# A change to a kernel

A Trainium2 kernel in raw Bass. Each change is traced through the code before it is run; then its result is given, and at the end why.

## The inputs

From the reference program:

~~~python
kernel_name = 'mk_xattn_seq_d4_seqx_r8_592f67'
~~~

The reference program's inputs, by name, type and shape:

~~~text
x: float32 [32, 64, 256]
ctx_2048: float32 [32, 64, 256]
mask_BxS2_ik0: int32 [32, 64]
mask_BxS2_bf1: bool [32, 64]
L0_xattn_ln1_scale: float32 [256]
L0_xattn_ln1_offset: float32 [256]
L0_xattn_wq1: float32 [256, 2048]
L0_xattn_bq1: float32 [2048]
L0_xattn_wk1: float32 [256, 2048]
L0_xattn_bk1: float32 [2048]
L0_xattn_wv1: float32 [256, 2048]
L0_xattn_bv1: float32 [2048]
L0_xattn_wo1: float32 [2048, 256]
L0_xattn_bo1: float32 [256]
L0_xattn_bias_k1: float32 [1, 1, 16, 128]
L0_xattn_bias_v1: float32 [1, 1, 16, 128]
L0_xattn_ln2_scale: float32 [256]
L0_xattn_ln2_offset: float32 [256]
L0_xattn_wq2: float32 [256, 2048]
L0_xattn_bq2: float32 [2048]
L0_xattn_wk2: float32 [256, 2048]
L0_xattn_bk2: float32 [2048]
L0_xattn_wv2: float32 [256, 2048]
L0_xattn_bv2: float32 [2048]
L0_xattn_wo2: float32 [2048, 256]
L0_xattn_bo2: float32 [256]
L0_xattn_bias_k2: float32 [1, 1, 16, 128]
L0_xattn_bias_v2: float32 [1, 1, 16, 128]
L0_xattn_ln_mlp_scale: float32 [256]
L0_xattn_ln_mlp_offset: float32 [256]
L0_xattn_w_fc1: float32 [256, 1024]
L0_xattn_b_fc1: float32 [1024]
L0_xattn_w_fc2: float32 [1024, 256]
L0_xattn_b_fc2: float32 [256]
L1_xattn_q_w: float32 [256, 256]
L1_xattn_q_b: float32 [256]
L1_xattn_kv_w: float32 [256, 512]
L1_xattn_kv_b: float32 [512]
L1_xattn_out_w: float32 [256, 256]
L1_xattn_out_b: float32 [256]
L1_xattn_postnorm_w: float32 [256]
L1_xattn_mlp_w1: float32 [256, 1024]
L1_xattn_mlp_b1: float32 [1024]
L1_xattn_mlp_w2: float32 [1024, 256]
L1_xattn_mlp_b2: float32 [256]
L2_xattn_ln1_w: float32 [256]
L2_xattn_ln1_b: float32 [256]
L2_xattn_q_w: float32 [256, 256]
L2_xattn_q_b: float32 [256]
L2_xattn_k_w: float32 [256, 256]
L2_xattn_k_b: float32 [256]
L2_xattn_v_w: float32 [256, 256]
L2_xattn_v_b: float32 [256]
L2_xattn_cproj_w: float32 [256, 256]
L2_xattn_cproj_b: float32 [256]
L2_xattn_ln2_w: float32 [256]
L2_xattn_ln2_b: float32 [256]
L2_xattn_fc_w: float32 [256, 1024]
L2_xattn_fc_b: float32 [1024]
L2_xattn_proj_w: float32 [1024, 256]
L2_xattn_proj_b: float32 [256]
L3_xattn_Wg: float32 [32, 64]
L3_xattn_bg: float32 [32]
L3_xattn_Wtheta: float32 [32, 64]
L3_xattn_btheta: float32 [32]
L3_xattn_Wphi: float32 [32, 64]
L3_xattn_bphi: float32 [32]
L3_xattn_Wz: float32 [64, 32]
L3_xattn_bz: float32 [64]
L3_xattn_gamma: float32 [64]
L3_xattn_beta: float32 [64]
~~~

## The kernel

This version passes the check below. Parts that the changes do not touch are left out, as marked.

~~~python
import math
from contextlib import ExitStack
import numpy as np
import concourse.bass as bass
from concourse import mybir
from concourse.alu_op_type import AluOpType as ALU
F32 = mybir.dt.float32
F32R = mybir.dt.float32r
I32 = mybir.dt.int32
U8 = mybir.dt.uint8
BF16 = mybir.dt.bfloat16
ACT = mybir.ActivationFunctionType
AX = mybir.AxisListType
P = 128
NB, SEQ, D = 32, 64, 256
TOK = NB * SEQ
TILES = TOK // P
KT = D // P
FF = 4 * D
FT = FF // P
CH = 512
NCH = TOK // CH
# ... lines 23 to 27 left out
NHP = H0 // 2
UPP = 2 * NCH
# ... lines 30 to 61 left out
def build(nc, wpack, ctxT, ctx_tok, x_in, mask1, mask2, cols_in, rows_in, vb_in, out, spill):
    ctx = ExitStack()
    with ctx:
        def sb(name, cols, dt=F32):
            return ctx.enter_context(nc.sbuf_tensor(name, [P, cols], dt))
        def semaphore(name):
            return ctx.enter_context(nc.semaphore(name))
# ... lines 69 to 77 left out
        def cut(t, k):
            return t.rearrange("p (k n) -> p k n", k=k)
# ... lines 80 to 91 left out
        split_arena = sb("split_arena", 4096, F32R)
# ... lines 93 to 96 left out
        ps = ctx.enter_context(nc.psum_tensor("ps", [P, 8, 512], F32))
# ... lines 98 to 104 left out
        def col(name, j=0, n=1):
            a = COLS[name][0] + j
            return cols[:, a:a + n]
        def row(name):
            return rows[:, ROWS.index(name), :]
        ident = col("ident", 0, P)
        s_cols, s_rows, s_ctx, s_raw, s_vb, s_mask, s_spill, s_back, s_out = (
            semaphore("s_" + s) for s in "cols rows ctx raw vb mask spill back out".split())
# ... lines 113 to 116 left out
        def split3(e, dst, lhs, rhs, start, stop):
            for n, (a, b) in enumerate(((0, 0), (0, 1), (1, 0))):
                last = e.matmul(dst, lhs[a], rhs[b], start=start and n == 0, stop=stop and n == 2,
                                skip_group_check=True)
# ... lines 121 to 155 left out
        def piece_act(e, n, nth, k):
            a = slice(k * PACK // F_PIECES, (k + 1) * PACK // F_PIECES)
            e.wait_ge(s_raw, n * 16 + 16)
            e.activation(W[n % 2][0][:, a], raw[:, a], ACT.Copy).then_inc(f_hi.sem, 1)
        def piece_dve(e, n, nth, k):
            a = slice(k * PACK // F_PIECES, (k + 1) * PACK // F_PIECES)
            e.wait_ge(f_hi.sem, f_hi.at(nth * F_PIECES + k))
            e.tensor_tensor(W[n % 2][1][:, a], raw[:, a], W[n % 2][0][:, a].bitcast(F32), ALU.subtract).then_inc(f_lo.sem, 1)
            if k == F_PIECES - 1:
                e.wait_ge(f_lo.sem, piece(nth, k))
                e.wait_ge(w_lo.sem, w_lo.at(n - 1))
                e.sem_inc(w_lo.sem, 1)
        def piece(nth, k):
            return f_lo.at((nth - 4) * F_PIECES + k)
        def split_dve(e, n, b, nth, pair=False):
# ... lines 171 to 200 left out
        def context_act(e):
            e.wait_ge(s_ctx, 16)
            for k in range(KT):
                e.activation(cT[0][:, k, :], ctxraw[:, k, :], ACT.Copy).then_inc(c_hi.sem, 1)
# ... lines 205 to 220 left out
        class Parts:
            def __init__(self, pe, act, dve, pool):
                self.pe, self.act, self.dve, self.pool = pe, act, dve, pool
        class Norm:
# ... lines 225 to 234 left out
            def split(self, e, c, l=0):
                e.wait_ge(self.s["lo"].sem, self.s["lo"].at(l * (NCH * KT) + c * KT + (KT - 1)))
            def dve(self, e, c, l=0):
                self.dve_stats(e, c, l)
                self.dve_x(e, c, l)
# ... lines 240 to 283 left out
            def dve_lo(self, e, c, l=0):
                for k in range(KT):
                    e.wait_ge(self.s["hi"].sem, self.s["hi"].at((l * NCH + c) * KT + k))
                    e.tensor_tensor(hT[1][:, k, bass.ds(c * CH, CH)], tn[:, k, :],
                                                      hT[0][:, k, bass.ds(c * CH, CH)].bitcast(F32), ALU.subtract).then_inc(self.s["lo"].sem, 1)
            def pool(self, e, c, row=None, l=0):
                self.pool_pow(e, c, l)
                self.pool_row(e, c, row, l)
            def pool_pow(self, e, c, l=0):
                g = l * NCH + c
                if self.kind != "none":
                    e.wait_ge(self.s["var"].sem, self.s["var"].at(g))
                    e.tensor_tensor(r0, vare, minus_half, ALU.pow).then_inc(self.s["pow"].sem, 1)
            def pool_row(self, e, c, row, l=0):
                g = l * NCH + c
                if row is not None:
                    e.wait_ge(self.s["x"].sem, self.s["x"].at(g))
                    settled(e)
                    xs = x_sb[:, bass.ds(c * TPC, TPC), :]
                    e.tensor_tensor(xs, xs, each(row, TPC), ALU.add).then_inc(self.x_plus.sem, 1)
            def pe(self, e, c, banks, l=0):
                g = l * NCH + c
                e.wait_ge(self.s["x"].sem, self.s["x"].at(g))
                e.wait_ge(self.s["ev"].sem, self.s["ev"].at(g * KT - 1))
                for k in range(KT):
                    for j in range(TPC):
                        ins = e.transpose(ps[:, banks[k], j * P:(j + 1) * P], xn[:, j, k * P:(k + 1) * P], ident)
                    ins.then_inc(self.s["T"].sem, 1)
# ... lines 312 to 316 left out
            def act(self, e, c, banks, l=0):
                for part in range(2 * KT):
                    self.act_part(e, c, banks, part, l)
            def act_part(self, e, c, banks, part, l=0):
# ... lines 321 to 327 left out
                else:
                    e.wait_ge(s["ev"].sem, s["ev"].at(g * KT + k))
                    e.activation(hT[0][:, k, bass.ds(c * CH, CH)], tn[:, k, :], ACT.Copy).then_inc(s["hi"].sem, 1)
# ... lines 331 to 342 left out
        BQ, BK, BV, BS, BT, BO, BW = 0, 1, 2, (3, 4), 5, 6, 7
# ... lines 344 to 348 left out
        class Step:
# ... lines 350 to 356 left out
            def pack(self, w):
                n = self.l * NHP + w
                return w_lo.at(n if self.i is None else self.i * 2 + n)
        def pe_step(e, z):
            t = z.t
            if z.live(0):
# ... lines 363 to 365 left out
                e.wait_ge(A["kb"].sem, z.at(A["kb"], 0))
# ... lines 367 to 372 left out
            if z.i is None and t in NORM_STEP:
                e.wait_ge(A["pt"].sem, z.at(A["pt"], -2))
                norm0.pe(e, NORM_STEP[t], NB0_HEAD, z.l)
            if z.live(1):
                u = t + 1
                w, c, hd = u // UPP, u % UPP // 2, u % 2
                if u % UPP == 0:
                    e.wait_ge(w_lo.sem, z.pack(w))
# ... lines 381 to 392 left out
            if z.live(-1):
                b = (t - 1) % 2
                e.wait_ge(A["nrm"].sem, z.at(A["nrm"], -1))
                e.wait_ge(A["pt"].sem, z.at(A["pt"], -2))
# ... lines 397 to 413 left out
            if z.live(-1):
                u = t - 1
                e.wait_ge(A["pt"].sem, z.at(A["pt"], -1))
# ... lines 417 to 438 left out
        def act_step(e, z):
# ... lines 440 to 447 left out
            if z.live(1):
                u = t + 1
                b = u % 2
                if u % UPP == 0:
                    e.wait_ge(w_lo.sem, z.pack(u // UPP))
# ... lines 453 to 456 left out
                e.activation(ks[b][:, :, 0:SEQ], cut(ps[:, BK, :], BPC), ACT.Identity, bias=head_col(u, 1)).then_inc(A["ke"].sem, 1)
            if z.live(-1):
# ... lines 459 to 463 left out
                e.activation(pts[u % 2][SEQ:P, :, SEQ:P], src[:, :, SEQ:P], ACT.Copy).then_inc(A["pt"].sem, 1)
# ... lines 465 to 470 left out
        def dve_step(e, z):
            t = z.t
            if z.live(1):
                u = t + 1
                if u % UPP == 0:
                    e.wait_ge(w_lo.sem, z.pack(u // UPP))
                e.wait_ge(A["S"].sem, z.at(A["S"], -1))
                e.tensor_copy(ks[u % 2][:, :, SEQ:KEYS0], each(head_col(u, 2), BPC)).then_inc(A["kb"].sem, 1)
# ... lines 479 to 486 left out
            if z.live(-4):
# ... lines 488 to 493 left out
                e.tensor_tensor(xs, cut(ps[:, BW, :], 2), xs, ALU.add).then_inc(A["acc"].sem, 1)
# ... lines 495 to 514 left out
        def run_units(e, step, l, head, tail):
            lead, turn, drain = 5, 2 * UPP, 4
# ... lines 517 to 523 left out
            for t in range(lead + trips * turn, UNITS + drain):
# ... lines 525 to 561 left out
        def nothing(e, t=None):
# ... lines 563 to 585 left out
        def out_row(l):
            return rows[:, bass.ds(l, 1), :].rearrange("p a d -> p (a d)")
        def pool_attend(e):
# ... lines 589 to 593 left out
            e.tensor_tensor(xs, xs, each(row("bo1"), TPC), ALU.add).then_inc(norm0.x_plus.sem, 1)
# ... lines 595 to 610 left out
            return run
        M = dict(zip("W1 W2".split(), stages("pe", 2, "m_W1 m_W2")))
        M |= zip("gel gh".split(), stages("act", 2, "m_gel m_gh"))
# ... lines 614 to 622 stand in the diff
            pack = (2 * NHP, 2 * NHP + 3, 2 * NHP + 6)[which]
            w1 = [w.rearrange("p (q k n) -> p q k n", k=KT, n=D) for w in W[pack % 2]]
            w2 = [cut(w, FT) for w in W[(pack + 1) % 2]]
            base = x_sb if residual is None else residual
# ... lines 627 to 641 left out
            def dve(e, c, first, last):
                if first and which == 0:
                    split_dve(e, pack + 1, (pack + 1) % 2, 3)
                for f in range(FT):
                    g = c * FT + f
# ... lines 647 to 652 stand in the diff
                        {"stats": n.dve_stats, "x": n.dve_x, "lo": n.dve_lo}[part](e, m, turn)
                    if last and seam is not None and f in (2, 4, 6):
                        piece_dve(e, seam, nth, f // 2 - 1)
                e.wait_ge(s["W2"].sem, s["W2"].at(c * FT + (FT - 1)))
                e.wait_ge(xr.sem, xr.at(c + x0))
                rt = base[:, bass.ds(c * TPC, TPC), :]
                e.tensor_tensor(x_sb[:, bass.ds(c * TPC, TPC), :],
                                              ps[:, 2:4, :].rearrange("p b (t d) -> p (b t) d", d=D), rt, ALU.add).then_inc(s["res"].sem, 1)
                if last and seam is not None:
                    piece_dve(e, seam, nth, F_PIECES - 1)
            @by_chunks
            def act(e, c, first, last):
                if first and which == 0:
                    split_act(e, pack + 1, (pack + 1) % 2, 3, False)
                for f in range(FT):
                    g = c * FT + f
                    e.wait_ge(s["W1"].sem, s["W1"].at(g))
                    e.wait_ge(s["gl"].sem, s["gl"].at(g - 2))
# ... lines 671 to 677 stand in the diff
                        e.wait_ge(s["W1"].sem, s["W1"].at((NCH - 1) * FT + f))
                        piece_act(e, seam, nth, f // 2)
            @by_chunks
            def pool(e, c, first, last):
# ... lines 682 to 695 stand in the diff
                    ins = split3(e, ps[:, f % 2, :], [w[:, f // 2, k, f % 2 * P:(f % 2 + 1) * P] for w in w1],
                                 [x[:, k, bass.ds(c * CH, CH)] for x in hT], k == 0, k == KT - 1)
                ins.then_inc(s["W1"].sem, 1)
            def start(e):
                norm.split(e, 0, l)
                e.wait_ge(w_lo.sem, w_lo.at(pack))
                up(e, 0, 0)
                up(e, 0, 1)
            @by_chunks
# ... lines 705 to 710 stand in the diff
                    elif not last:
                        norm.split(e, c + 1, l)
                        up(e, c + 1, 0)
                    if first and which == 0 and f == 0:
                        e.wait_ge(w_lo.sem, w_lo.at(pack + 1))
                    if first and which and f % 2 == 0:
                        e.wait_ge(f_lo.sem, piece(2 * which + 3, f // 2))
                    e.wait_ge(s["gl"].sem, s["gl"].at(c * FT + f))
                    if f == 0:
                        e.wait_ge(s["res"].sem, s["res"].at(c - 1))
                    for j in range(TPC):
                        ins = split3(e, ps[:, 2 + j // 2, j % 2 * D:(j % 2 + 1) * D],
# ... lines 723 to 728 stand in the diff
                        e.wait_ge(s["W1"].sem, s["W1"].at(NCH * FT - 1))
                        e.sem_inc(w_used.sem, 1)
                if last:
                    e.wait_ge(s["W2"].sem, s["W2"].at(NCH * FT - 1))
                    e.sem_inc(w_used.sem, 1)
            return s, start, Parts(pe, act, dve, pool)
        G = H1 // 2
# ... lines 736 to 741 stand in the diff
                self.at, self.number, self.emptied, self.ahead, self.bank = {}, {}, {}, {}, {}
                self.total = {self.ON_ACT: 0, self.ON_DVE: 0}
                self.newest = {}
# ... lines 745 to 754 stand in the diff
                        if use[0] != "norm":
                            self.number[use] = len(self.number) + 1
# ... lines 757 to 763 stand in the diff
            NU = NB // UB
            UH = HT // SEQ // UB
            NS = KT * UB
            NH = NB * SEQ // HT
            pack = 2 * NHP + 2 + 3 * (layer - 1)
# ... lines 769 to 777 stand in the diff
                arena, [2 * KT * 4 * P, G * P, 2 * G * P, 2 * 2 * 4 * D, NB // 4 * SEQ // 2, KT * HT, 2 * KT * 4 * nk] + [UB * KT * SEQ] * 2)
            raw_mask = t[:, 0:NB // 4 * SEQ].bitcast(I32) if own else arena[:, ARENA - P:].bitcast(U8)
            kv = [cut(a, KT) for a in carve(split_arena[:, 8 * D:], [KT * 4 * P] * 2)]
            qz = [cut(a, 8) for a in carve(qz, [KT * 4 * P] * 2)]
# ... lines 782 to 786 left out
            pt = cut(pt, G)
            maskb = maskb.bitcast(BF16)
            pick = carve(small[:, 72:72 + 2 * PW], [PW] * 2)
            sel32, sel, spare = small[:, 168:172], small[:, 172:174].bitcast(BF16), small[:, 174:175]
# ... lines 791 to 793 left out
            asp = [[cut(split_arena[:, (2 * r + i) * D:(2 * r + i + 1) * D], KT) for i in range(2)] for r in range(2)]
            slots = Slots()
            slots.put(-1, ("q", 0), ("kc", 0), *([("kh", 0)] if own else []))
            slots.put(0, ("v", 0, 0), ("row",), *([("v", 0, 1)] if own else [("q", 1)]))
            for u in range(NU + 2):
# ... lines 799 to 801 left out
                if own:
# ... lines 803 to 808 left out
                    if more and r in (2, 3):
                        slots.put(u, ("v", nh, r - 2))
                    if u in (2, 3):
                        slots.put(u, ("norm", norm, NCH - 1, u - 2))
# ... lines 813 to 828 stand in the diff
            def out_of(use):
                if use[0] == "norm":
                    return use[1].s["ev"].sem, use[1].s["ev"].at(use[2] * KT + use[3])
                return (A_out if use[0] in slots.ON_ACT else V_out), slots.emptied[use]
            def bank_of(use):
                return ps[:, slots.bank[use], :]
            def weights(e, k):
                e.wait_ge(f_lo.sem, piece(nth_pack - 1, k))
# ... lines 837 to 843 stand in the diff
                    use[1].pe_half(e, use[2], slots.bank[use], use[3])
                    return
                h = use[1] if use[0] != "row" else None
                if use[0] in ("q", "kc", "kh"):
# ... lines 848 to 857 left out
                elif use[0] == "v":
                    if h == 0:
                        weights(e, 2)
                    if own:
                        e.wait_ge(kv_done, h + 1)
                    for m in range(2):
                        r = use[2] * 2 + m
                        i = h * nv + r
                        for k in range(KT):
                            if own:
                                lhs = [x[:, k, r * P:(r + 1) * P] for x in kv]
                            else:
                                lhs = [x[:, k, i * P:(i + 1) * P] for x in cT]
# ... lines 871 to 878 left out
                else:
                    e.wait_ge(lo_done, 2 * h + 2 if own else h + 1)
# ... lines 881 to 883 left out
                ins.then_inc(J_in, 1)
            def pe_scores(e, u):
                h, r = u // UH, u % UH
                if r == 0:
                    e.wait_ge(q_mask, h + 1)
                    e.wait_ge(*out_of(("kh" if own else "kc", h)))
                if u == 0:
                    e.wait_ge(mask_ready, layer)
                    e.wait_ge(before.sem, before.at(NCH - 1))
# ... lines 893 to 908 left out
                ins.then_inc(S_done, 1)
            def pe_transpose(e, u):
                e.wait_ge(exp_done, u + 1)
# ... lines 912 to 963 stand in the diff
                if use[0] == "norm":
                    b = (slots.bank[use],) * KT
                    use[1].act_part(e, use[2], b, use[3])
# ... lines 967 to 969 left out
                h, bank = use[1], bank_of(use)
                e.wait_ge(J_in, number[use])
                if use[0] == "q":
                    if h:
                        e.wait_ge(q_mask, h)
                    for m in range(KT):
                        ins = e.activation(qp[:, m, :], bank[:, m * HT:(m + 1) * HT], ACT.Identity, bias=col(qb, m))
                elif use[0] == "v":
                    i = use[2]
                    if h >= 2:
                        e.wait_ge(P_done, (h - 1) * UH)
# ... lines 981 to 987 left out
                else:
                    if h >= 2:
                        e.wait_ge(S_done, (h - 1) * UH)
# ... lines 991 to 994 left out
                ins.then_inc(A_out, 1)
            def load_mask(e):
                for j in range(G // KT):
                    e.dma_start(raw_mask[PW * j:PW * j + 4, :], mask.rearrange("(i b) s -> i (b s)", i=4)).then_inc(s_mask, 16)
            def act(e):
                for use in uses_of[-1]:
                    act_use(e, use)
                e.activation(spare, col("one"), ACT.Exp)
                if own:
                    e.wait_ge(before.sem, before.at(NCH - 1))
                    e.dma_start(spill.rearrange("(t p) d -> p t d", p=P), x_sb).then_inc(s_spill, 16)
                for u in range(NU + 1):
                    if 1 <= u <= NU:
                        e.wait_ge(T_done, u)
                        if u > 1:
                            e.wait_ge(P_done, u - 1)
                        e.activation(pt, ps[:, BT[0]:BT[0] + 2, :].rearrange("p b (g n) -> p (b g) n", n=P), ACT.Copy).then_inc(p_copied, 1)
                    for use in uses_of[u][:1]:
                        act_use(e, use)
# ... lines 1014 to 1035 stand in the diff
                bank = bank_of(use)
                e.wait_ge(J_in, number[use])
                if use[0] == "row":
                    ins = e.tensor_tensor(brow, bank[:, 0:D], row(out_row), ALU.add)
                else:
                    p = use[1]
                    if p % 4 == 0:
                        e.wait_ge(x_bias, 1 + p // 4)
                    ins = e.tensor_tensor(x_sb[:, p, :], bank[:, 0:D], x_sb[:, p, :], ALU.add)
                ins.then_inc(V_out, 1)
            def dve_lo(e, w):
                p, part = (w // 2, slice(w % 2 * SEQ, (w % 2 + 1) * SEQ)) if own else (w, slice(0, P))
                e.wait_ge(hi_done, w + 1)
                e.tensor_tensor(asp[p % 2][1][:, :, part], cut(o[:, 0:KT * UB * SEQ], KT),
                                asp[p % 2][0][:, :, part].bitcast(F32), ALU.subtract).then_inc(lo_done, 1)
            def dve(e):
# ... lines 1052 to 1056 left out
                e.tensor_copy(bvs[0], col(vb, 0, KT)).then_inc(b_split, 1)
                e.wait_ge(b_split, 1)
                e.tensor_tensor(bvs[1], col(vb, 0, KT), bvs[0].bitcast(F32), ALU.subtract).then_inc(b_split, 1)
                e.wait_ge(sel_done, 1)
                e.tensor_copy(sel, sel32)
# ... lines 1062 to 1068 stand in the diff
                        cells = ps[:, 0:G // KT, 0:KT * P].rearrange("p j (g n) -> p j g n", n=nk)
                        e.wait_ge(S_done, u + 1)
                        if u:
                            e.wait_ge(sub_done, u)
                        e.tensor_reduce(mx[u % 2], cells, axis=AX.X, op=ALU.max).then_inc(max_done, 1)
                        e.wait_ge(max_done, u + 1)
                        if u >= 2:
                            e.wait_ge(T_done, u - 1)
# ... lines 1077 to 1087 stand in the diff
                        e.wait_ge(inv_done, w + 1)
                        if w:
                            e.wait_ge(lo_done, w)
                        e.tensor_tensor(o[:, 0:UB * KT * SEQ].rearrange("p (k b n) -> p b k n", b=UB, k=KT),
# ... lines 1092 to 1097 stand in the diff
                        norm.dve_x(e, NCH - 1)
                    if u == 4:
                        norm.dve_lo(e, NCH - 1)
                    step, first = (8, 9) if own else (4, 5)
                    for c in range(NCH - 1):
                        at = first + step * c
                        if u == at:
                            e.wait_ge(*out_of(("out", 4 * c + 3)))
# ... lines 1106 to 1116 stand in the diff
                ins.then_inc(v_zero, 1)
                for h in range(NH):
                    if own:
                        if h:
                            e.wait_ge(*out_of(("v", h - 1, 1)))
# ... lines 1122 to 1128 left out
                        ins.then_inc(kv_done, 1)
                    e.wait_ge(*out_of(("q", h)))
                    if h == 0:
                        e.wait_ge(before.sem, before.at(NCH - 1))
                    if h >= 2:
                        e.wait_ge(S_done, (h - 1) * UH)
# ... lines 1135 to 1137 left out
                    ins.then_inc(q_mask, 1)
                    if h == 0:
                        norm.pool_pow(e, NCH - 1)
                        e.wait_ge(*out_of(("row",)))
                        if own:
                            e.wait_ge(s_spill, 16)
                    if h % 2 == 0:
                        c = h // 2
                        e.wait_ge(norm.s["x"].sem, norm.s["x"].at(c))
                        xs = x_sb[:, c * TPC:(c + 1) * TPC, :]
                        e.tensor_tensor(xs, xs, each(brow, TPC), ALU.add).then_inc(x_bias, 1)
# ... lines 1149 to 1165 stand in the diff
        (z_c,) = (s.phase(16) for s in stages("", 0, "z_c"))
        (z_o,) = (s.phase(NCH) for s in stages("", 0, "z_o"))
        (z_p,) = (s.phase(1) for s in stages("", 0, "z_p"))
        (z_w,) = (s.phase(NCH // 2) for s in stages("", 0, "z_w"))
        s_ct = [semaphore(f"s_ct{b}") for b in range(2)]
# ... lines 1171 to 1183 left out
        def sp_context(e):
            e.wait_ge(mlp2["res"].sem, mlp2["res"].at(0))
# ... lines 1186 to 1190 left out
        def pe_tiles(e):
            e.wait_ge(mlp2["res"].sem, mlp2["res"].at(NCH - 1))
            for t in range(-1, TILES + 3):
# ... lines 1194 to 1213 left out
                if 0 <= u < TILES:
                    e.wait_ge(yT_ok, u + 1)
                    wait(e, wy_ok, u)
                    e.matmul(ps[:, 7, 0:D], col("wz", 0, P)[0:2 * CI, :], yT[u % 2][0:2 * CI, :], start=True, stop=True).then_inc(wy_done, 1)
# ... lines 1218 to 1230 left out
                if 0 <= u < TILES:
                    e.wait_ge(fT_ok, u + 1)
                    wait(e, yT_ok, u)
                    for jh in range(2):
                        for a in range(2):
                            ins = e.matmul(ps[a * CI:(a + 1) * CI, 6, 0:D], gx[u % 4][:, jh, a * CI:(a + 1) * CI],
                                           fT[:, (2 * a + jh) * D:(2 * a + jh + 1) * D], start=jh == 0, stop=jh == 1,
                                           skip_group_check=True)
                    ins.then_inc(Y_done, 1)
        def act_tiles(e):
            for t in range(TILES + 2):
                u = t - 2
                if u >= 0:
                    e.wait_ge(zT_done, u + 1)
                    wait(e, Y_done, u)
                    e.activation(cut(fT, 2), ps[:, 4:6, :], ACT.Copy).then_inc(fT_ok, 1)
# ... lines 1247 to 1255 left out
                if u >= 0:
                    e.wait_ge(Y_done, u + 1)
                    wait(e, wy_done, u - 1)
                    e.activation(yT[u % 2][0:2 * CI, :], ps[0:2 * CI, 6, 0:D], ACT.Copy).then_inc(yT_ok, 1)
# ... lines 1260 to 1269 left out
        def dve_tiles(e):
            for t in range(-1, TILES + 3):
# ... lines 1272 to 1280 left out
                if u < TILES:
# ... lines 1282 to 1285 left out
                    e.tensor_scalar(ph[b][lower, :], ps[upper, 0, 0:D], col("bph")[lower, :], None, ALU.add).then_inc(tp_ok, 1)
                    wait(e, Y_done, u - 3)
                    e.tensor_tensor(gx[u % 4], cut(ps[:, 1, 0:4 * CI], 2), each(row("bg")[:, 0:2 * CI], 2), ALU.add).then_inc(gx_ok, 1)
                u = t - 3
                if u >= 0:
                    e.wait_ge(wy_done, u + 1)
                    e.tensor_scalar(wy[:, u, :], ps[:, 7, 0:D], col("bz"), None, ALU.add).then_inc(wy_ok, 1)
# ... lines 1293 to 1300 left out
            count = [0]
            def then(ins):
                ins.then_inc(z_c.sem, 1)
                e.wait_ge(z_c.sem, z_c.at(count[0]))
                count[0] += 1
            e.wait_ge(z_st, TILES)
# ... lines 1307 to 1321 left out
            for c in range(NCH):
                w, x = wy[:, c * TPC:(c + 1) * TPC, :], x_sb[:, c * TPC:(c + 1) * TPC, :]
                if c % 2 == 0:
                    then(e.tensor_scalar(w, w, zs[8], zs[10], ALU.subtract, ALU.mult))
                    e.scalar_tensor_tensor(x, w, col("bet"), x, ALU.add, ALU.add).then_inc(z_o.sem, 1)
# ... lines 1327 to 1355 left out
        def act_program(e):
            begin(e, "act")
            act_attend(e)
# ... lines 1359 to 1365 stand in the diff
            mlp2_part.act(e)
            act_tiles(e)
        def dve_program(e):
# ... lines 1369 to 1375 left out
            dve_tiles(e)
        def pool_program(e):
            begin(e, "pool")
# ... lines 1379 to 1385 stand in the diff
            pool_tiles(e)
        block = ctx.enter_context(nc.Block())
        block.sync(sp_program)
# ... lines 1389 to 1392 left out
def kernel(**inputs):
# ... lines 1394 to 1420 left out
    vb = np.stack([np.concatenate(p) for p in pairs])
    consts = np.zeros((P, NCOL), np.float32)
    def put(name, *vectors):
        blocks = [a.reshape(-1, P).T if a.ndim == 1 else a for a in vectors]
        block = np.concatenate(blocks, axis=1)
        consts[:block.shape[0], COLS[name][0]:COLS[name][0] + block.shape[1]] = block
    one, nil = np.ones(D, np.float32), np.zeros(D, np.float32)
# ... lines 1428 to 1443 left out
    for name, w in (("bth", "btheta"), ("bph", "bphi"), ("bz", "bz"), ("gam", "gamma"), ("bet", "beta")):
        put(name, np.tile(v[f3 + w], 2)[:, None])
# ... lines 1446 to 1471 left out
    spill = nc.dram_tensor("spill", (TOK, D), F32, kind="Internal").ap()
# ... lines 1473 to 1475 left out
~~~

## The check

Each version is built for the chip and then run in the instruction-level simulator with its race detector on. The run must end, and the outputs must be finite and agree with the reference within bounds. A version can fail by a data race, a semaphore race, a deadlock, NaN or inf, wrong values, a read of memory that it has not written, or a refusal by the build. The simulator fills memory that was never written with NaN and refuses most reads of bytes that still belong to an earlier tile.

## Change 1, to the kernel above

~~~diff
--- before.py
+++ after.py
@@ -614,9 +614,9 @@
         M |= zip("gl res".split(), stages("dve", 2, "m_gl m_res"))
         gelu, resid = arena[:, 0:2 * CH], cut(arena[:, 2 * CH:2 * CH + TILES * D], TILES)
         gelu = cut(gelu, 2)
-        gsp = [[split_arena[:, (2 * b + i) * CH:(2 * b + i + 1) * CH] for i in range(2)] for b in range(2)]
+        gsp = [[split_arena[:, a * CH:(a + 1) * CH] for a in b] for b in ((0, 2), (3, 1))]
         (r_plus,) = stages("pool", 2, "r_plus")
-        def mlp(which, func, norm, nxt, out_row, residual, seam):
+        def mlp(which, func, norm, nxt, out_row, residual, seam, front=None):
             s = {k: v.phase(NCH * (1 if k == "res" else FT)) for k, v in M.items()}
             xr, x0 = (r_plus.phase(NCH), 0) if residual is not None else (norm.x_plus, 2 * NCH if which == 0 else 0)
             l = 2 if which == 0 else 0
@@ -647,6 +647,8 @@
                     e.wait_ge(s["gh"].sem, s["gh"].at(g))
                     e.wait_ge(s["W2"].sem, s["W2"].at(g - 2))
                     e.tensor_tensor(gsp[f % 2][1], gelu[:, f % 2, :], gsp[f % 2][0].bitcast(F32), ALU.subtract).then_inc(s["gl"].sem, 1)
+                    if first and f == 0 and front is not None:
+                        front.last.dve(e)
                     for n, part, m, turn in norm_work("dve", f, c, first):
                         if part == "stats" and not first:
                             e.wait_ge(s["res"].sem, s["res"].at(m))
@@ -671,7 +673,11 @@
                     e.activation(gelu[:, f % 2, :], ps[:, f % 2, :], func, bias=col(f"fb{which}", f)).then_inc(s["gel"].sem, 1)
                     e.wait_ge(s["gel"].sem, s["gel"].at(g))
                     e.wait_ge(s["W2"].sem, s["W2"].at(g - 2))
+                    if first and f == 0 and front is not None:
+                        e.wait_ge(*front.asp_read)
                     e.activation(gsp[f % 2][0], gelu[:, f % 2, :], ACT.Copy).then_inc(s["gh"].sem, 1)
+                    if first and f == 0 and front is not None:
+                        front.last.act(e)
                     for n, part, m, turn in norm_work("act", f, c, first):
                         n.act_part(e, m, banks, part, turn)
                     if last and seam is not None and f % 2:
@@ -682,14 +688,16 @@
                 if first and which == 0:
                     for j in range(1, NCH):
                         norm.pool(e, j, row(out_row), l)
+                if first and which:
+                    norm.pool(e, NCH - 1, norm.row)
                 if residual is not None:
+                    if first:
+                        e.wait_ge(s_back, 16)
                     rt = base[:, bass.ds(c * TPC, TPC), :]
                     settled(e)
                     e.tensor_tensor(rt, rt, each(row(out_row), TPC), ALU.add).then_inc(xr.sem, 1)
-                if not (first and which == 0):
-                    n, m = (norm, NCH - 1) if first else (nxt, c - 1)
-                    if n is not None:
-                        n.pool(e, m, n.row)
+                if not first and nxt is not None:
+                    nxt.pool(e, c - 1, nxt.row)
             def up(e, c, f):
                 e.wait_ge(s["gel"].sem, s["gel"].at(c * FT + (f - 2)))
                 for k in range(KT):
@@ -705,6 +713,8 @@
             def pe(e, c, first, last):
                 for f in range(FT):
                     if first and f == 0:
+                        up(e, 0, 2)
+                    elif first and f == 1:
                         pass
                     elif f + 1 < FT:
                         up(e, c, f + 1)
@@ -723,6 +733,8 @@
                                      [g[:, j * P:(j + 1) * P] for g in gsp[f % 2]],
                                      [w[:, f, :] for w in w2], f == 0 and j % 2 == 0, f == FT - 1)
                     ins.then_inc(s["W2"].sem, 1)
+                    if first and f == 0 and front is not None:
+                        front.last.pe(e)
                     for n, _, m, turn in norm_work("pe", f, c, first):
                         n.pe(e, m, banks, turn)
                     if last and f == FT - 2:
@@ -736,6 +748,8 @@
         PW = 2 * DH1
         HT = CH // 2
         mask_ready = semaphore("mask_ready")
+        class Next:
+            lead = after_act = last = asp_read = None
         class Slots:
             ON_ACT, ON_DVE = ("q", "kc", "kh", "v"), ("out", "row")
             def __init__(self):
@@ -745,10 +759,10 @@
             def put(self, u, *uses):
                 for use in uses:
                     self.at.setdefault(u, []).append(use)
-            def count(self, first, last):
+            def count(self, first, pair, last):
                 for u in range(-1, last):
                     for i, use in enumerate(self.at.get(u, ())):
-                        self.bank[use] = first[i] if u < 0 else (7, 5)[i % 2]
+                        self.bank[use] = first[i] if u < 0 else pair(i, use)
                         self.ahead[use] = self.newest.get(self.bank[use])
                         self.newest[self.bank[use]] = use
                         self.newest[u, self.bank[use]] = use
@@ -757,7 +771,7 @@
                             who = self.ON_ACT if use[0] in self.ON_ACT else self.ON_DVE
                             self.total[who] += 1
                             self.emptied[use] = self.total[who]
-        def narrow(layer, norm, nxt, qb, kb, vb, out_row, mask, before, drain):
+        def narrow(layer, norm, nxt, qb, kb, vb, out_row, mask, before, then):
             own = layer == 1
             nk = 2 * SEQ if own else SEQ
             UB = 1 if own else 2
@@ -769,9 +783,9 @@
             wb = W[pack % 2]
             nth_pack, nth_pool = next(FAST), next(POOLED)
             scale = 1.0 / (DH1 if own else math.sqrt(DH1))
-            BT, BP = (4, 5), 6
-            S_done, T_done, P_done, P_half, J_in, A_out, q_mask, V_out, kv_done = (
-                semaphore(f"h{layer}_{n}") for n in "scores probsT values half filled act_out qmask dve_out keysvalues".split())
+            BT, BP, BJ = (4, 5), (6,) if own else (5, 6), (7, 5) if own else (7, 4)
+            S_done, T_done, P_done, J_in, A_out, q_mask, V_out, kv_done = (
+                semaphore(f"h{layer}_{n}") for n in "scores probsT values filled act_out qmask dve_out keysvalues".split())
             max_done, sub_done, exp_done, p_copied, inv_done, mul_done, hi_done, lo_done, x_bias, sel_done, b_split, v_zero = (
                 semaphore(f"h{layer}_{n}") for n in "max sub exp copied inv mul hi lo xbias sel bsplit vzero".split())
             qz, pt, t, v, maskb, qp, kT, o, inv = carve(
@@ -813,16 +827,19 @@
                     if u >= 14 and u % 8 in (6, 7):
                         slots.put(u, ("norm", nxt, (u - 14) // 8, u % 8 - 6))
                 else:
-                    if u >= 2:
-                        slots.put(u, ("out", u - 2))
                     if more and u:
                         slots.put(u, *([("q", nh)] if r == 0 else []), *([("kc", nh)] if r == 0 or nh == 1 else []),
                                   *([("v", nh, 0)] if r == 1 else []))
-                    if u in (2, 3):
-                        slots.put(u, ("norm", norm, NCH - 1, u - 2))
-                    if u >= 7 and u % 4 == 3 and (u - 7) // 4 < NCH - 1:
-                        slots.put(u, *(("norm", nxt, (u - 7) // 4, k) for k in range(KT)))
-            slots.count((7, 5, 4), NU + 2)
+                    n, c = (norm, NCH - 1) if u < 7 else (nxt, (u - 7) // 4)
+                    early = u == 3 or (u >= 7 and u % 4 == 3 and c < NCH - 1)
+                    if early:
+                        slots.put(u, ("norm", n, c, 0))
+                    if u >= 2:
+                        slots.put(u, ("out", u - 2))
+                    if early:
+                        slots.put(u, ("norm", n, c, 1))
+            slots.count((7, 5, 4) if own else (7, 4),
+                        lambda i, use: BJ[i % 2] if own or not use[0] in ("q", "kc", "v", "out", "norm") else BJ[use[0] in ("kc", "norm")], NU + 2)
             number = slots.number
             n_uses = len(number)
             uses_of = {u: slots.at.get(u, ()) for u in range(-1, NU + 2)}
@@ -837,7 +854,7 @@
             def pe_use(e, u, use):
                 if slots.ahead[use] is not None:
                     e.wait_ge(*out_of(slots.ahead[use]))
-                if slots.bank[use] == BT[1] and 1 <= u <= NU:
+                if slots.bank[use] == BJ[1] and 1 <= u <= NU:
                     e.wait_ge(p_copied, u)
                 bank = bank_of(use)
                 if use[0] == "norm":
@@ -912,52 +929,54 @@
                 if u:
                     e.wait_ge(p_copied, u)
                 for half in range(2):
-                    use = slots.newest.get((u if u else 0, BT[half])) or (slots.newest.get((-1, BT[half])) if u == 0 else None)
+                    use = slots.newest.get((u, BT[half])) or (slots.newest.get((-1, BT[half])) if u == 0 else None)
                     if use is not None:
                         e.wait_ge(*out_of(use))
+                    if BT[half] == BP[0] and u:
+                        e.wait_ge(mul_done, u)
                     for n in range(4):
                         ins = e.transpose(ps[:, BT[half], n * P:(n + 1) * P], t[u % 2][:, 4 * half + n, :], ident)
                 ins.then_inc(T_done, 1)
-            def pe_values(e, u, b):
+            def pe_values(e, u):
                 h, r = u // UH, u % UH
-                if b == 0:
-                    e.wait_ge(p_copied, u + 1)
-                    if u:
-                        e.wait_ge(mul_done, u)
-                    e.wait_ge(*out_of(("v", h, r // 2 if own else 0)))
-                else:
-                    e.wait_ge(P_half, u + 1)
+                e.wait_ge(p_copied, u + 1)
+                if u:
+                    e.wait_ge(mul_done, u)
+                e.wait_ge(*out_of(("v", h, r // 2 if own else 0)))
                 for what in range(2):
                     for k in range(KT):
                         for half in range(2):
-                            for j in range(G // KT):
-                                rows_b = slice(b * nk, (b + 1) * nk)
-                                at = (b * 2 + what) * KT * SEQ + k * SEQ
-                                lhs = (v[h % 2][half][rows_b, r, k * P + j * PW:k * P + (j + 1) * PW] if what == 0
-                                       else pick[half][rows_b, :])
-                                ins = e.matmul(ps[j * PW:(j + 1) * PW, BP, at:at + SEQ], lhs,
-                                               pt[rows_b, j * KT + k, half * SEQ:(half + 1) * SEQ],
-                                               start=half == 0, stop=half == 1, skip_group_check=True)
-                ins.then_inc(P_done if b == UB - 1 else P_half, 1)
+                            for b in range(UB):
+                                for j in range(G // KT):
+                                    rows_b = slice(b * nk, (b + 1) * nk)
+                                    at = what * KT * SEQ + k * SEQ
+                                    lhs = (v[h % 2][half][rows_b, r, k * P + j * PW:k * P + (j + 1) * PW] if what == 0
+                                           else pick[half][rows_b, :])
+                                    ins = e.matmul(ps[j * PW:(j + 1) * PW, BP[b], at:at + SEQ], lhs,
+                                                   pt[rows_b, j * KT + k, half * SEQ:(half + 1) * SEQ],
+                                                   start=half == 0, stop=half == 1, skip_group_check=True)
+                ins.then_inc(P_done, 1)
             def pe(e):
                 e.wait_ge(norm.s["ev"].sem, norm.s["ev"].at((NCH - 1) * KT - 1))
                 for use in uses_of[-1]:
                     pe_use(e, -1, use)
-                for u in range(NU + 2):
+                for u in range(NU + 1):
                     if u < NU:
                         pe_scores(e, u)
                     if 1 <= u <= NU:
                         pe_transpose(e, u - 1)
                     if u == NU:
                         e.wait_ge(sub_done, NU)
-                        drain(e)
-                    behind = list(range(UB)) if 1 <= u <= NU else []
+                        then.lead(e)
                     for i, use in enumerate(uses_of[u]):
-                        if i and behind:
-                            pe_values(e, u - 1, behind.pop(0))
+                        if i == 1 and u:
+                            pe_values(e, u - 1)
                         pe_use(e, u, use)
-                    for b in behind:
-                        pe_values(e, u - 1, b)
+                    if len(uses_of[u]) < 2 and u:
+                        pe_values(e, u - 1)
+            def pe_last(e):
+                for use in uses_of[NU + 1]:
+                    pe_use(e, NU + 1, use)
                 e.wait_ge(J_in, n_uses)
                 e.sem_inc(w_used.sem, 1)
             def act_use(e, use):
@@ -1014,22 +1033,29 @@
                     if u < NU:
                         e.wait_ge(sub_done, u + 1)
                         e.activation(t[u % 2], t[u % 2], ACT.Exp, scale=scale).then_inc(exp_done, 1)
-                    for use in uses_of[u][1:UB]:
+                        if u == NU - 1:
+                            e.activation(spare, col("one"), ACT.Gelu_apprx_tanh)
+                    for use in uses_of[u][1:] if not own else ():
                         act_use(e, use)
-                    if 1 <= u <= NU:
-                        w = u - 1
-                        p, part = (w // 2, slice(w % 2 * SEQ, (w % 2 + 1) * SEQ)) if own else (w, slice(0, P))
-                        e.wait_ge(mul_done, w + 1)
-                        if p >= 2 and part.start == 0:
-                            e.wait_ge(J_in, number["out", p - 2])
-                        e.activation(asp[p % 2][0][:, :, part], cut(o[:, 0:KT * UB * SEQ], KT), ACT.Copy).then_inc(hi_done, 1)
-                    for use in uses_of[u][UB:]:
+                    if 1 <= u < NU:
+                        act_hi(e, u - 1)
+                    for use in uses_of[u][1:] if own else ():
                         act_use(e, use)
-                    if NU - 2 <= u:
+                    if NU - 2 <= u < NU:
                         e.wait_ge(J_in, number["v", NH - 1, nv // 2 - 1])
                         piece_act(e, pack + 2, nth_pack, u - (NU - 2))
+            def act_hi(e, w):
+                p, part = (w // 2, slice(w % 2 * SEQ, (w % 2 + 1) * SEQ)) if own else (w, slice(0, P))
+                e.wait_ge(mul_done, w + 1)
+                if p >= 2 and part.start == 0:
+                    e.wait_ge(J_in, number["out", p - 2])
+                e.activation(asp[p % 2][0][:, :, part], cut(o[:, 0:KT * UB * SEQ], KT), ACT.Copy).then_inc(hi_done, 1)
+            def act_last(e):
+                act_hi(e, NU - 1)
+                piece_act(e, pack + 2, nth_pack, 2)
                 e.wait_ge(J_in, n_uses)
                 piece_act(e, pack + 2, nth_pack, F_PIECES - 1)
+                then.after_act(e)
             def dve_use(e, use):
                 if use[0] not in slots.ON_DVE:
                     return
@@ -1062,7 +1088,7 @@
                 e.wait_ge(s_mask, 16 * 4 * layer)
                 e.tensor_scalar(maskb, raw_mask, 0.0, NEG, ALU.is_equal, ALU.mult).then_inc(mask_ready, 1)
                 e.wait_ge(mask_ready, layer)
-                for u in range(NU + 2):
+                for u in range(NU + 1):
                     if u >= 2:
                         dve_lo(e, u - 2)
                     if u < NU:
@@ -1077,11 +1103,11 @@
                         m4 = mx[u % 2].rearrange("p j (g a) -> p j g a", a=1).to_broadcast([P, G // KT, NS, nk])
                         e.tensor_tensor(t[u % 2].rearrange("p (j k) (b n) -> p j (k b) n", k=KT, n=nk), cells, m4,
                                         ALU.subtract).then_inc(sub_done, 1)
-                    for use in uses_of[u]:
+                    for use in uses_of[u] if own else ():
                         dve_use(e, use)
                     if 1 <= u <= NU:
                         w = u - 1
-                        both = ps[:, BP, 0:UB * 2 * KT * SEQ].rearrange("p (b s k n) -> p b s k n", b=UB, s=2, k=KT)
+                        both = ps[:, BP[0]:BP[0] + UB, 0:2 * KT * SEQ].rearrange("p b (s k n) -> p b s k n", s=2, k=KT)
                         e.wait_ge(P_done, w + 1)
                         e.reciprocal(inv[:, 0:UB * KT * SEQ].rearrange("p (b k n) -> p b (k n)", b=UB, k=KT),
                                      both[:, :, 1, :, :].rearrange("p b k n -> p b (k n)")).then_inc(inv_done, 1)
@@ -1092,6 +1118,8 @@
                                         both[:, :, 0, :, :],
                                         inv[:, 0:UB * KT * SEQ].rearrange("p (b k n) -> p b k n", b=UB, k=KT),
                                         ALU.mult).then_inc(mul_done, 1)
+                    for use in uses_of[u] if not own else ():
+                        dve_use(e, use)
                     if u == 0:
                         norm.dve_stats(e, NCH - 1)
                     if u == 1:
@@ -1106,11 +1134,19 @@
                             nxt.dve_stats(e, c)
                         if u == at + 1:
                             nxt.dve_x(e, c)
-                        if u == at + (7 if own else 3):
+                        if u == at + (7 if own else 3) and u < NU:
                             nxt.dve_lo(e, c)
-                    if NU - 1 <= u:
-                        piece_dve(e, pack + 2, nth_pack, u - (NU - 1))
-                piece_dve(e, pack + 2, nth_pack, 3)
+                    if u == NU - 1:
+                        piece_dve(e, pack + 2, nth_pack, 0)
+            def dve_last(e):
+                dve_lo(e, NU - 1)
+                if own:
+                    nxt.dve_lo(e, NCH - 2)
+                piece_dve(e, pack + 2, nth_pack, 1)
+                for use in uses_of[NU + 1]:
+                    dve_use(e, use)
+                for k in (2, 3):
+                    piece_dve(e, pack + 2, nth_pack, k)
             def pool(e):
                 for a in v[0] + v[1]:
                     ins = e.memset(a.rearrange("p m n -> p (m n)"), 0.0)
@@ -1149,17 +1185,27 @@
                     if h == 1:
                         split_pool(e, pack + 1, (pack + 1) % 2, nth_pool, False)
                     if h >= 3 and h % 2 == 1:
-                        nxt.pool(e, (h - 3) // 2, nxt.row)
+                        nxt.pool_pow(e, (h - 3) // 2)
+                    if h >= 4 and h % 2 == 0:
+                        nxt.pool_row(e, h // 2 - 2, nxt.row)
+                nxt.pool_row(e, NCH - 2, nxt.row)
+            then.asp_read = J_in, number["out", TILES - 2]
+            then.last = Parts(pe_last, act_last, dve_last, None)
             return load_mask, Parts(pe, act, dve, pool)
+        next1, next2 = Next(), Next()
         norm1 = Norm("none", 0.0, static_affine("one"))
         mlp0, mlp0_start, mlp0_part = mlp(0, ACT.Gelu, norm0, norm1, "b_fc2", None, 2 * NHP + 2)
         rms1 = Norm("rms", 1e-6, static_affine("rms"))
-        load_mask1, narrow1_part = narrow(1, norm1, rms1, "l1q", "l1k", "l1v", "out_b", mask1, mlp0["res"], lambda e: mlp1_start(e))
+        load_mask1, narrow1_part = narrow(1, norm1, rms1, "l1q", "l1k", "l1v", "out_b", mask1, mlp0["res"], next1)
         norm2 = Norm("layer", 1e-5, static_affine("l2n"))
-        mlp1, mlp1_start, mlp1_part = mlp(1, ACT.Gelu_apprx_tanh, rms1, norm2, "mlp_b2", resid, 2 * NHP + 5)
+        mlp1, mlp1_start, mlp1_part = mlp(1, ACT.Gelu_apprx_tanh, rms1, norm2, "mlp_b2", resid, 2 * NHP + 5, next1)
         norm2m = Norm("layer", 1e-5, static_affine("l2m"), row=row("proj_b"))
-        load_mask2, narrow2_part = narrow(2, norm2, norm2m, "l2q", "l2k", "l2v", "cproj_b", mask2, mlp1["res"], lambda e: mlp2_start(e))
-        mlp2, mlp2_start, mlp2_part = mlp(2, ACT.Gelu_apprx_tanh, norm2m, None, None, None, None)
+        load_mask2, narrow2_part = narrow(2, norm2, norm2m, "l2q", "l2k", "l2v", "cproj_b", mask2, mlp1["res"], next2)
+        mlp2, mlp2_start, mlp2_part = mlp(2, ACT.Gelu_apprx_tanh, norm2m, None, None, None, None, next2)
+        def fetch_residual(e):
+            e.dma_start(resid, spill.rearrange("(t p) d -> p t d", p=P)).then_inc(s_back, 16)
+        next1.lead, next1.after_act = mlp1_start, fetch_residual
+        next2.lead, next2.after_act = mlp2_start, nothing
         F_done, pj_done, zT_done, Y_done, wy_done, z_exp, fT_ok, yT_ok, z_max, z_neg, tp_ok, z_rec, gx_ok, wy_ok, z_st, z_nrm = (
             semaphore(f"z_{n}") for n in
             "F proj probsT Y wy exp fT yT max neg thetaphi rec gx wbias stats norm".split())
@@ -1359,7 +1405,6 @@
             mlp0_part.act(e)
             load_mask1(e)
             narrow1_part.act(e)
-            e.dma_start(resid, spill.rearrange("(t p) d -> p t d", p=P)).then_inc(s_back, 16)
             mlp1_part.act(e)
             load_mask2(e)
             narrow2_part.act(e)
@@ -1379,7 +1424,6 @@
             pool_attend(e)
             mlp0_part.pool(e)
             narrow1_part.pool(e)
-            e.wait_ge(s_back, 16)
             mlp1_part.pool(e)
             narrow2_part.pool(e)
             mlp2_part.pool(e)
~~~

### Trace

1. Hunks in order.
 - `gsp` slots become ((0,2),(3,1)) of `split_arena`; `mlp` gains `front`.
 - MLP DVE: `front.last.dve` after the first `gl`.
 - MLP ACT: a wait on `front.asp_read` before the first `gh`, then `front.last.act`.
 - MLP Pool: `norm.pool` moves first, and the `s_back` wait moves inside.
 - MLP PE: `up(e, 0, 2)` at f = 0, nothing at f = 1, `front.last.pe` after the first W2.
 - `Next` is new; `count` takes `pair`; `narrow` takes `then`.
 - Banks: BP is (6,) or (5,6), BJ is (7,5) or (7,4); `P_half` goes.
 - Layer 2's slot order puts norm half 0, then out, then norm half 1.
 - `pe_transpose` and `pe_values` are rewritten; the PE, ACT and DVE loops run to NU instead of NU + 1, and the rest moves to `pe_last`, `act_last`, `dve_last`.
 - Pool splits `nxt.pool` into pow and row; the residual fetch moves into `after_act`.

2. Constants. TOK = 2048, TILES = 16, NCH = 4, KT = 2, HT = 256, NH = 8. Layer 1: UB = 1, NU = 32, UH = 4. Layer 2: UB = 2, NU = 32/2 = 16, UH = 2.

3. gsp against asp. `asp` pair 0 is columns 0–511 (slot 0), pair 1 is 512–1023 (slot 1). The first `gh` writes slot 0, last read by out 14. ACT waits `J_in` at `number["out", TILES - 2]`, which covers it. In layer 2, `("out", u - 2)` puts out 14 at u = 16, inside the PE loop, and out 15 at u = 17. Slot 1 is written by DVE at f = 1, after `gh(1)`, which ACT issues after `act_last` has waited `J_in` for `n_uses`. That closes the last out's read.

4. Can the tail deadlock at f = 0? PE issues `up(0,2)` after `gel(0)`, then waits `gl(0)`. That needs `gh(0)`, which needs only out 14, already issued. Out 15 then needs `lo_done` from `dve_lo(NU - 1)`, which follows `gl(0)` on DVE, and `act_hi(NU - 1)`, which follows `gh(0)` on ACT. `up(0,0)` and `up(0,1)` came from `then.lead`. No cycle here.

5. Gelu and the residual. `gelu` (arena 0–1023) lies over `qz`. The first gelu write waits `W1`, behind all scores in PE order, and the Trainium skill states that matmuls complete in program order. The residual fetch at arena 1024–5119 comes after `J_in` reaches `n_uses`. Pool waits `s_back` before touching `rt`. Closed.

6. Layer 2 banks. Bank 5 holds transpose half 1 and values b = 0. The transpose waits `mul_done, u` (`BT[half] == BP[0]`), and values wait `p_copied, u + 1`. Bank 4 holds transpose half 0, kc, norm and, at u = 0, row; `pe_use` waits `p_copied, u`, and the transpose waits the newest use of the preceding trip. Norm halves 0 and 1 share bank 4, and the `ahead` wait on `ev` orders them. The two values b now go to different banks. Closed.

7. Pieces. ACT emits 0 and 1 at u = NU-2 and NU-1, then 2 and 3 in `act_last`. DVE emits 0 at u = NU-1, then 1, 2, 3 in `dve_last`. PE at f = 0 needs piece 0 only, and at f = 2 piece 1, which follows `front.last.pe`. Closed.

8. Does every `nxt.dve_lo` still happen? The line is `if u == at + (7 if own else 3) and u < NU`, with `at = first + step * c`, c = 0, 1, 2.
 Layer 1: at = 9, 17, 25, so dve_lo falls at 16, 24, 32. The guard drops 32 (NU = 32), and `dve_last` makes it up: `if own: nxt.dve_lo(e, NCH - 2)`.
 Layer 2: `step, first` = (4, 5), at = 5, 9, 13, so dve_lo falls at 8, 12, 16. NU is 16, so `16 < 16` is false and chunk 2 is dropped. In `dve_last` the call stands under `if own`, so layer 2 does not make it up. The old line had no `u < NU`, and its loop ran it at 16.

9. Could another line supply it? ACT evacuates norm2m chunk 2 at u = 15 (`u % 4 == 3`, c = 2), so `hi` does reach chunk 2, but only DVE increments `lo`. The MLP's `norm_work` lines are left out. For layer 1 the same `mlp` code runs with `which` nonzero, and chunk NCH-2 comes there from `dve_last`. The first trip's Pool line names `norm.pool(e, NCH - 1, norm.row)`, so the part finished inside the MLP is chunk 3. Nothing printed adds chunk 2 for layer 2.

10. Consequence. `dve_lo` gives KT = 2 increments of `lo` per chunk. In mlp2, norm is norm2m, l = 0. Chunks 0 and 1 give four; chunk 3, if it runs, makes six. `norm.split` waits `lo.at(c * KT + 1)`: c = 0 and 1 are met. For c = 2 the sixth increment is needed, which chunk 3 would supply with `hT[1]` chunk 2 left stale. For c = 3 the eighth is needed and never comes. PE would stop there at the latest; ACT and DVE then wait for `W1`.
 If the left-out lines of `act_part` wait for the preceding chunk's `lo` before rewriting `tn`, the stop comes earlier, on ACT. Both are hangs. Skipping a read of `tn` adds no race.

11. Pool order. `pool_pow` runs at h = 3, 5, 7, `pool_row` for 0, 1 at h = 4, 6 and for 2 after the loop; all three chunks are covered. mlp1 and mlp2 do chunk 3 first. Closed.

12. Weighing. The bank moves, the slot swap and the tail interleaving close. The lost `dve_lo` of chunk 2 in layer 2 holds on every schedule: two `lo` increments are missing and `norm.split(e, 3)` cannot be met. Stale `hT[1]` would be a wrong value, but the run would not end for it to be compared. The forecast is a hang in the last MLP.

Verdict before the run: it deadlocks (chance of passing: 5 in 100).

### Result

The version deadlocked.

~~~text
DeadlockException: Deadlock detected!
simulate(): machine quiescent with 52 timeline(s) still parked — deadlock:
  core 0 I-14941: parked on SemWait { wait: SyncWait { sync_type: semaphore, id: 164, ant_name: Some("m_gl"), wait_mode: sem_ge_imm, wait_value: Some(72), wait_reg: None }, receive_overhead_ns: 29 }
  core 0 I-14959: p
~~~

## Trying a fix

Step 8 found this fault. With 32 `gl` increments per MLP and the 2 ahead from `stages("dve", 2, ...)`, `m_gl` 72 is 2 + 64 + 6, so `mlp2`, the `gl` of g = 5. That fits the earlier stop of step 10, likely at chunk 3's left-out wait. The message is cut at I-14959.

~~~diff
--- before.py
+++ after.py
@@ -1141,6 +1141,5 @@
             def dve_last(e):
                 dve_lo(e, NU - 1)
-                if own:
-                    nxt.dve_lo(e, NCH - 2)
+                nxt.dve_lo(e, NCH - 2)
                 piece_dve(e, pack + 2, nth_pack, 1)
                 for use in uses_of[NU + 1]:
~~~

Both layers drop chunk 2 in the loop through `u < NU`, and `dve_last` now supplies it once in each, giving `lo` its eight increments. ACT issues the layer 2 chunk 2 `hi` at u = 15, before `act_last`, so no new cycle forms. The call comes before chunk 3's norm work. The remaining risk is a later fault in `mlp2` or the tiles that the hang concealed, such as a race over a bank. Chance of passing: 88 in 100.

The patched version passed the check.

The run confirms that the missing chunk 2 `lo` caused the hang and that no second fault followed in the simulator; the patched version was not run on a chip. It does not show which wait stopped first: chunk 3's wait and ACT's `hi` at u = 15 rest on lines that are left out. The patch cures the fault. It gives up only layer 2's place in the loop at u = 16; letting that call through the guard is another place, untested.

## Why change 1 failed

The deciding rule comes from the code: a wait for a count can be met only if the program contains that many increments, and here two were absent on every schedule. Before the change, DVE's loop ran over `range(NU + 2)` and the line had no `u < NU`, so u = 16 in layer 2 and u = 32 in layer 1 both made the call. A chip would be harmed too (not run): the Trainium skill's page "Debugging Trainium Hangs" lists unsatisfiable semaphore waits as a cause of kernel hangs.

The trace in hindsight. The forecast was right. Step 8 decided it, with step 9 finding no other printed line that supplies the call. Two statements are false. Step 1 says the "PE, ACT and DVE loops run to NU instead of NU + 1"; ACT's loop was already `for u in range(NU + 1)`, and only PE's and DVE's were shortened. Step 10 says that with PE stopped at `norm.split(e, 3)` "ACT and DVE then wait for `W1`"; ACT would, but DVE's printed waits are on `gh` and `W2`, and it would stop at the `W2` wait that ends chunk 2, because PE reaches that split before the last `W2` of chunk 2.

Step 10 left two stops open. The message points to chunk 0, so its conditional earlier stop is the likely one, though whether it is on ACT is not shown. Step 9's claim that `hi` reaches chunk 2, and step 10's account of chunk 3, rest on left-out lines. The patched version passed, which bears out the missing call but does not settle these details.

To carry over. When a change shortens a pipeline loop and moves its last trips into a tail, list every call that the new guard drops, for each configuration of the shared function, and check that the tail makes it up in each.
